# Two residual layers: normalised spectral mixing, then a normalised box filter

A Trainium2 kernel in raw Bass, and a series of changes to it. Each change is traced through the code, then its result is given.

The kernel handles eight batches of a 16-channel 512 by 512 image, held in `img` as 64 row steps over 128 partitions. In `layer0` the scalar engine normalises a row into `gp`, the tensor engine transposes it into `xt_ps` and applies a Hilbert transform from `xT` into bank 0 of `h_ps`, and `mix` multiplies by matrices that the sync queue streams into `bd`. Values are split into a high and a low half, and the products of high with high, high with low and low with high are summed in PSUM. `layer1` normalises again, forms moving row sums, applies a 15-wide band product and adds the result to `img` before the store. Each engine runs its own stream, and counting semaphores, some of them primed to 1, order the hand-offs by row number n, by chunk or by batch.

## The inputs

The reference program's inputs, by name, type and shape:

~~~text
x: float32 [8, 16, 512, 512]
L0_conv_w_real: float32 [16, 16, 3, 3]
L0_conv_w_imag: float32 [16, 16, 3, 3]
L0_conv_b_real: float32 [16]
L0_conv_b_imag: float32 [16]
~~~

## The kernel

This version passes the check below. Parts that the changes do not touch are left out, as marked.

~~~python
import itertools
from contextlib import ExitStack
import numpy as np
import concourse.bass as bass
from concourse import mybir
F32 = mybir.dt.float32
F16 = mybir.dt.float16
ALU = mybir.AluOpType
ACT = mybir.ActivationFunctionType
P = 128
B, C, H, W = 8, 16, 512, 512
HB = P // C
HL = HB // 2
HP = P // 2
T = H // HB
GROUP = 2 * HB
HALF = W // 2
NZ = 5
HZ = HALF + 8
K = 15
R = K // 2
EPS = 1e-5
CHUNK = 4
NCH = T // CHUNK
SCRATCH = 16
NDIFF = T - K
LAG = 16
NQ = W // P
BAND = P + 2 * R
BOX_SCALE = 16.0
PRIMED = 1
ROW_SCALE = 32.0
MAT_SCALE = 2048.0
TAB_SCALE = 65536.0
NS = 3
USES = [len(range(s, T // 2, NS)) for s in range(NS)]
NV = 3 * C
QUARTER = HALF // 4
NG = 4
GROUP_T = 4
REC = 12 * HP
WRAP_SCALE = 4096.0
TABLES = ["ident", "prev", "next_", "group_mean", "cosw",
          "to_virtual", "from_virtual", "stack_virtual", "low_rows", "c_mask", "trig_h", "trig_swapped", "virt_h",
          "hilbert_kernel", "wrap_h16", "ident16", "hl_mask16", "hb_mask16", "band16", "hilbert16"]
IN_DRAM = ("hilbert_kernel", "wrap_h16")
def tables():
# ... lines 48 to 57 left out
    def kern(n):
        n = np.asarray(n)
        odd = n % 2 == 1
        return np.where(odd, 2.0 / W / np.tan(np.pi * np.where(odd, n, 1) / W), 0.0)
    def split(v):
        high = v.astype(np.float16)
        return np.stack([high, (v - high).astype(np.float16)], 1)
# ... lines 65 to 94 left out
    out = {
# ... lines 96 to 108 left out
        "hilbert_kernel": np.tile(kern(np.arange(W)), (P, 1)),
# ... lines 110 to 112 left out
def build(nc, x, w_real, w_imag, b_real, b_imag, tab, bd_dram, out):
    x_v = x.rearrange("b c (s hl t) w -> b s c hl (t w)", s=2, hl=HL)
    out_v = out.rearrange("b c (s hl t) w -> b s c hl (t w)", s=2, hl=HL)
    with ExitStack() as ctx:
        def sb(name, shape, dt=F32):
            return ctx.enter_context(nc.sbuf_tensor(name, shape, dt))
        def sem(name):
            return ctx.enter_context(nc.semaphore(name))
# ... lines 121 to 166 left out
        xt_ps = ctx.enter_context(nc.psum_tensor("xt_ps", [P, 8, P], F16))
        h_ps = ctx.enter_context(nc.psum_tensor("h_ps", [P, 2, W], F32))
        p0_own = [ctx.enter_context(nc.psum_tensor(f"p0_{i}", [P, W], F32)) for i in range(3)]
        p0 = [p0_own[0][:], h_ps[:, 1], p0_own[1][:], p0_own[2][:]]
        p1 = ctx.enter_context(nc.psum_tensor("p1", [P, W], F32))
        p2 = ctx.enter_context(nc.psum_tensor("p2", [P, W], F32))
# ... lines 173 to 176 left out
        setup_chain, setup_done = sem("setup_chain"), sem("setup_done")
        vmat_spaced, vmat_in = sem("vmat_spaced"), sem("vmat_in")
        loaded = [sem(f"loaded{k}") for k in range(NCH)]
        uvw_ready, uv_summed, rows_counted = sem("uvw_ready"), sem("uv_summed"), sem("rows_counted")
# ... lines 181 to 194 left out
        bd_in = [sem(f"bd_in{s}") for s in range(NG)]
        g_done, g_split, xt_made, xt_kept, h_made, h_kept, h_split = (
            sem("g_done"), sem("g_split"), sem("xt_made"), sem("xt_kept"), sem("h_made"), sem("h_kept"),
            sem("h_split"))
        p1_half, p2_half, p0_half = sem("p1_half"), sem("p2_half"), sem("p0_half")
        mix_step = sem("mix_step")
        p1_ready, p2_ready, p0_ready = sem("p1_ready"), sem("p2_ready"), sem("p0_ready")
        t1_done, t2_done, t_added, q_done, x1_done = (sem("t1_done"), sem("t2_done"), sem("t_added"), sem("q_done"),
                                                      sem("x1_done"))
        x1_counted, half_made, x1_whole, stat_fixed = (sem("x1_counted"), sem("half_made"), sem("x1_whole"),
                                                       sem("stat_fixed"))
# ... lines 206 to 231 left out
        def parity(ap):
            return ap.rearrange("p (j two) -> p two j", two=2)
        def halves(ap):
            return ap.rearrange("p (a j) -> p a j", a=2)
# ... lines 236 to 238 left out
                def part(f):
                    return base[:, f, j].unsqueeze(1).broadcast_to([P, T, C])
                def trig(f):
                    return tb["trig_swapped" if j % 2 else "trig_h"][:, f].unsqueeze(2).broadcast_to([P, T, C])
# ... lines 243 to 250 left out
        def _(sp):
# ... lines 252 to 264 left out
            def load(b, k):
                for i in range(2):
                    sp.dma_start(img[i * HP:(i + 1) * HP, k * CHUNK:(k + 1) * CHUNK, :].rearrange("p t w -> p (t w)"),
                                 x_v[b, i, :, :, k * CHUNK * W:(k + 1) * CHUNK * W]).then_inc(loaded[k], 16)
            def store(b, j, s):
                sp.wait_ge(row_out, PRIMED + b * T + j * 2 + 2)
                for i in range(2):
                    sp.dma_start(out_v[b, i, :, :, j * (2 * W):(j + 1) * (2 * W)],
                                 ob[s][i * HP:(i + 1) * HP].rearrange("p t w -> p (t w)")).then_inc(stored[s], 16)
# ... lines 274 to 276 left out
            for k in range(3):
                sp.dma_start(vmat[k * C:(k + 1) * C, :, :].rearrange("p j m -> p (j m)"),
                             spaced16[32 * k:32 * k + C, :, :].rearrange("p j m -> p (j m)")).then_inc(vmat_in, 16)
            sp.wait_ge(vmat_in, 48)
            sp.wait_ge(setup_done, 1)
            for k in range(NCH - SCRATCH // CHUNK, NCH):
# ... lines 283 to 291 left out
            def matrices(b):
                def fetch(t, s):
                    sp.dma_start(bd_all[:, s], bd_dram[t]).then_inc(bd_in[s], 16)
                    sp.dma_start(wrap_mat[s][:], tab["wrap_h16"][t]).then_inc(bd_in[s], 16)
                sp.wait_ge(uv_summed, PRIMED + (b + 1) * NCH)
                for t in range(NG):
                    fetch(t, t)
                with sp.Fori(1, T // NG) as i:
                    for s in range(NG):
                        sp.wait_ge(p0_ready, b * T + i * NG + (PRIMED + s - NG + 1))
                        fetch(i * NG + s, s)
            def refill(b, k):
                last = (k + 1) * CHUNK - 1
                if last < T - K:
                    sp.wait_ge(moved, b * NDIFF + last + 1)
                elif last <= T - R - 2:
                    sp.wait_ge(turned, b * T + last + R + 2)
                else:
                    sp.wait_ge(row_out, PRIMED + b * T + last + 1)
                load(b + 1, k)
# ... lines 312 to 330 left out
        def _(pe):
            mm = nc.tensor.matmul
            pe.wait_ge(tab_in, 16 * len(tb))
            def group_mean(n):
                pe.wait_ge(s_mean, n)
                mm(c_ps[:, 16:17], tb["group_mean"][:], sc[:, 0:1], start=True, stop=True).then_inc(s_gmean, 1)
            def group_variance(n):
                pe.wait_ge(s_dev, n)
                mm(c_ps[:, 17:18], tb["group_mean"][:], sc[:, 3:4], start=True, stop=True).then_inc(s_gvar, 1)
            def hold():
                nc.tensor.transpose(xt_ps[:, 0, :], tb["ident16"][:], tb["ident16"][:])
            def turn(parts, rows=P):
                for l in range(2):
                    for k in range(4):
                        m = nc.tensor.transpose(xt_ps[:, 4 * l + k, 0:rows], parts[0:rows, l, k * P:(k + 1) * P],
                                                tb["ident16"][0:rows, 0:rows])
                return m
            def hilbert(dst, cols, rows=P):
                for a in range(2):
                    for half in range(2):
                        k = 2 * (1 - a) + half
                        for i, (lx, lt) in enumerate(((0, 0), (0, 1), (1, 0))):
                            m = mm(dst(a), xT[:, 4 * lx + k, 0:rows], tb["hilbert16"][:, lt, k, 0:cols],
                                   start=(half == 0 and i == 0), stop=(half == 1 and i == 2))
                return m
            def product(dst, mat, j, parts, start, stop):
                for i, (lm, lp) in enumerate(((0, 0), (0, 1), (1, 0))):
                    m = mm(dst, mat(6 * lm + j), parts(lp), start=start and i == 0, stop=stop and i == 2)
                return m
            def edge_terms(mat, rows):
                def add(c0, c1, j, z, first, last):
                    for i, (lm, lp) in enumerate(((0, 0), (0, 1), (1, 0))):
                        m = mm(c_ps[0:rows, c0:c1], mat(6 * lm + j), z(lp), start=first and i == 0,
                               stop=last and i == 2, skip_group_check=True)
                    return m
                def opp(f):
                    return lambda l: hv[l][0:rows, :, HALF + f:HALF + f + 2].rearrange("p a f -> p f a")
                def same(f):
                    return lambda l: hv[l][0:rows, ::-1, HALF + f:HALF + f + 1]
                add(0, 4, 3, opp(0), True, False)
                add(2, 6, 5, opp(2), False, False)
                add(2, 4, 2, same(2), False, False)
                return add(2, 4, 4, same(4), False, True)
            def sum_row(b, k, s, r, row, start=False, stop=False):
                if r == 0:
                    pe.wait_ge(loaded[s], b * 32 + 32)
                    pe.wait_ge(uvw_ready, b * NCH + k + 1)
                w = uvw[s % 2][:, 3 * r:3 * r + 3, :].rearrange("p j c -> p (j c)")
                m = mm(uv_ps[0:NV, :], w, img[:, row, :], start=start, stop=stop)
                if r == CHUNK - 1:
                    m.then_inc(uv_summed, 1)
            def sum_rows(b, k):
                for r in range(CHUNK):
                    sum_row(b, k, k, r, k * CHUNK + r, start=(k == 0 and r == 0),
                            stop=(k == NCH - 1 and r == CHUNK - 1))
            def front_turn(n, s):
                pe.wait_ge(g_split, PRIMED + n + 1)
                pe.wait_ge(xt_kept, PRIMED + n)
                turn(gp[s]).then_inc(xt_made, 1)
            def front_hilbert(n):
                pe.wait_ge(xt_kept, PRIMED + n + 1)
                pe.wait_ge(h_split, PRIMED + n)
                hilbert(lambda a: h_ps[:, 0, a * HALF:(a + 1) * HALF], HALF).then_inc(h_made, 1)
            def layer0(b):
                pe.wait_ge(s_scale, b * 2 + 1)
                mm(c_ps[0:NV, 18:20], tb["to_virtual"][:], sc[:, 8:10], start=True, stop=True).then_inc(s_vsum, 1)
                pe.wait_ge(kappa_made, b + 1)
                for i in range(3):
                    for f in range(3):
                        m = mm(c_tab[:, i], block_mat[:, 3 * i + f, :], kappa[:, f], start=(f == 0), stop=(f == 2))
                m.then_inc(c_made, 1)
                def vm(j):
                    return vmat[:, j, :]
                pe.wait_ge(vg_split, b + 1)
                hold()
                turn(gp[3], NV).then_inc(vxt_made, 1)
                pe.wait_ge(vxt_kept, b + 1)
                hilbert(lambda a: h_ps[0:NV, a, 0:HALF + NZ], HALF + NZ, NV).then_inc(vh_made, 1)
                front_turn(b * T, 0)
                pe.wait_ge(xt_kept, PRIMED + b * T + 1)
                pe.wait_ge(s_vscale, b + 1)
                pe.wait_ge(vh_split, b + 1)
                pe.wait_ge(c_kept, b + 1)
                hold()
                edge_terms(vm, NV)
                for pt, jg, jh in ((p1[:], 2, 3), (p2[:], 4, 5), (p0[0], 0, 1)):
                    product(pt[0:NV, :], vm, jg, lambda l: gp[3][0:NV, l, :], True, False)
                    m = product(pt[0:NV, :], vm, jh, lambda l: hv[l][:, :, 0:HALF], False, True)
                m.then_inc(v_mixed, 1)
                front_hilbert(b * T)
                front_turn(b * T + 1, 1)
                def front(i, s, first):
                    n = b * T + i * NG + s
                    if first * NG + s + 1 < T:
                        front_hilbert(n + 1)
                    if first * NG + s + 2 < T:
                        front_turn(n + 2, (s + 2) % NG)
                def mix(i, s, first):
                    n = b * T + i * NG + s
                    def low(h, j):
                        return bd[s][h * HP:(h + 1) * HP, j, :]
                    def g_part(h, l):
                        return gp[s][h * HP:(h + 1) * HP, l, :]
                    def h_part(h, l):
                        return hp[s % 2][h * HP:(h + 1) * HP, l]
                    def half_terms(bank, j, i3, half, opens, closes):
                        lm, lp = ((0, 0), (0, 1), (1, 0))[i3]
                        for own in (True, False):
                            out_half = half if own else 1 - half
                            m = mm(bank[out_half * HP:(out_half + 1) * HP, :],
                                   low(half, 6 * lm + (j if own else j + 1)),
                                   (g_part if own else h_part)(half, lp),
                                   start=opens and i3 == 0, stop=closes and i3 == 2, skip_group_check=True)
                        return m
                    pe.wait_ge(bd_in[s], 32 * (b * (T // NG) + i + 1))
                    pe.wait_ge(h_split, PRIMED + n + 1)
                    pe.wait_ge(t1_done, PRIMED + n)
                    pe.sem_inc(mix_step, 1)
                    first_half = [(p1[:], 2)] * 3 + [(p0[s], 0)] * 3 + [(p2[:], 4)] * 3
                    for r in range(10):
                        if r == 1:
                            pe.wait_ge(t2_done, PRIMED + n)
                            pe.sem_inc(mix_step, 1)
                        if r == 3 and first > 0:
                            pe.wait_ge(x1_done, PRIMED + n - (NG - 1))
                            pe.sem_inc(mix_step, 1)
                        if r < 9:
                            bank, j = first_half[r]
                            if r == 6:
                                pe.wait_ge(p2_half, n + 1)
                                pe.sem_inc(mix_step, 1)
                            m = half_terms(bank, j, r % 3, 0, r < 6, r >= 6)
                            if r == 2:
                                m.then_inc(p1_half, 1)
                            if r == 5:
                                m.then_inc(p0_half, 1)
                            if r == 8:
                                m.then_inc(p2_ready, 1)
                        if r >= 1:
                            bank, j = first_half[(r + 5) % 9]
                            if r == 4:
                                pe.wait_ge(p1_half, n + 1)
                                pe.sem_inc(mix_step, 1)
                            if r == 7:
                                pe.wait_ge(p0_half, n + 1)
                                pe.sem_inc(mix_step, 1)
                            m = half_terms(bank, j, (r - 1) % 3, 1, r <= 3, r > 3)
                            if r == 3:
                                m.then_inc(p2_half, 1)
                            if r == 6:
                                m.then_inc(p1_ready, 1)
                    if first == 0 and s == 0:
                        pe.wait_ge(v_wrap, b + 1)
                    mm(p0[s], wrap_mat[s][:], wrap_row[:], start=False, stop=True, skip_group_check=True).then_inc(p0_ready, 1)
                front(0, 0, 0)
                pe.wait_ge(v_rows, b + 1)
                mm(p0[2], tb["stack_virtual"][:], vrow[0:NV, :, :], start=True, stop=True).then_inc(v_stacked, 1)
                pe.wait_ge(v_means, b + 1)
                for j in range(3):
                    m = mm(c_ps[:, 40 + 2 * j:42 + 2 * j], tb["from_virtual"][:, j, :], vmean[:], start=True, stop=True)
# ... lines 491 to 507 left out
                def turn_row(u, *terms):
                    for k in range(NQ):
                        for i, (mat, row) in enumerate(terms):
                            m = mm(turned_ps[u % 2][:, k, :], row[:, k * P:(k + 1) * P], mat,
                                   start=(i == 0), stop=(i == len(terms) - 1))
                    m.then_inc(turned, 1)
# ... lines 514 to 518 left out
                                 (turn_mat["neg_prev"], img[:, u + T - R - 1, :]))
                    elif u < T - R:
                        pe.wait_ge(moved, b * NDIFF + u - R)
                        turn_row(u, (turn_mat["ident"], diff[u % 2]))
                    else:
                        pe.wait_ge(row_kept, b * R + u - (T - R) + 1)
                        turn_row(u, (turn_mat["next_"], kept_row[u - (T - R)]),
                                 (turn_mat["neg_ident"], img[:, u - R - 1, :]))
                def box_row(u):
                    pe.wait_ge(low_done, b * T + u + 1)
                    pe.wait_ge(row_out, PRIMED + b * T + u)
                    for k in range(NQ):
                        lo, hi = max(k * P - R, 0), min(k * P + P + R, W)
                        for l in range(2):
                            m = mm(p0[0][:, lo:hi], parts[u % 2][:, l, k, :],
                                   tb["band16"][:, lo - k * P + R:hi - k * P + R],
                                   start=(u == 0 and k == 0 and l == 0),
                                   stop=(u == T - 1 and k == NQ - 1 and l == 1), skip_group_check=True)
                    m.then_inc(banded, 1)
                pe.wait_ge(head_ready, b + 1)
                pe.wait_ge(tail_ready, b + 1)
                turn_row(0, (tb["ident"][:], head[:]), (tb["prev"][:], tail[:]))
                pe.wait_ge(mean_made, b + 1)
                mm(c_ps[:, 24:24 + C], sc[:, 24:25].broadcast_to([P, P]), mean_in[:], start=True, stop=True).then_inc(mean_spread, 1)
                pe.wait_ge(mats_ready, b * 4 + 2)
                for u in range(T):
                    if u + 1 < T:
                        if u + 1 == T - R:
                            pe.wait_ge(mats_ready, b * 4 + 4)
                        turn_step(u + 1)
                    box_row(u)
                    if follow and u >= LAG:
                        row = u - LAG
                        sum_row(b + 1, row // CHUNK, row // CHUNK, row % CHUNK, row, start=(row == 0))
                if follow:
                    for k in range((T - LAG) // CHUNK, NCH):
                        sum_rows(b + 1, k)
                    group_mean(b * 2 + 3)
                    group_variance(b * 2 + 3)
            for k in range(NCH):
                if k == NCH - SCRATCH // CHUNK:
                    pe.wait_ge(setup_done, 1)
                    pe.wait_ge(vmat_in, 48)
                sum_rows(0, k)
            group_mean(1)
            group_variance(1)
            with pe.Fori(0, B - 1) as b:
                layer0(b)
                layer1(b, True)
            layer0(B - 1)
            layer1(B - 1, False)
        @block.scalar
        def _(act):
            def copy(out_, in_):
                return nc.scalar.activation(out_, in_, ACT.Identity)
            def deviation(n):
                act.wait_ge(s_var, n)
                nc.scalar.activation(sc[:, 5:6], sc[:, 4:5], ACT.Sqrt).then_inc(s_sd, 1)
            act.wait_ge(setup_done, 1)
            with act.Fori(0, B) as b:
                deviation(b * 2 + 1)
                act.wait_ge(s_scale, b * 2 + 1)
                act.wait_ge(row_out, PRIMED + b * T)
                def normalise(i, s, first=1):
                    n = b * T + i * NG + s
                    if first > 0:
                        act.wait_ge(p0_ready, PRIMED + n - (NG - 1))
                    row = parity(img[:, i * NG + s, :])
                    act.wait_ge(g_split, PRIMED + n)
                    nc.scalar.activation(halves(gp[s][:, 0, :]), row, ACT.Identity, bias=sc[:, 9:10], scale=sc[:, 8:9])
                    nc.scalar.activation(halves(g32), row, ACT.Identity,
                                         bias=sc[:, 9:10], scale=sc[:, 8:9]).then_inc(g_done, 1)
                def keep_turned(n):
                    act.wait_ge(xt_made, n + 1)
                    act.wait_ge(h_made, PRIMED + n)
                    nc.scalar.activation(xT.rearrange("p k (s m) -> p k s m", s=2)[:, :, ::-1, :],
                                         xt_ps[:].rearrange("p k (s m) -> p k s m", s=2),
                                         ACT.Identity).then_inc(xt_kept, 1)
                def keep_hilbert(n, s, first=1):
                    act.wait_ge(h_made, PRIMED + n + 1)
                    if first * NG + s > 1:
                        act.wait_ge(p0_ready, PRIMED + n - 1)
                    nc.scalar.activation(hp[s % 2][:, 0], halves(h_ps[:, 0]), ACT.Identity,
                                         scale=1.0 / TAB_SCALE).then_inc(h_kept, 1)
                def add_half_row(n, t, s):
                    act.wait_ge(half_made, n + 1)
                    for a in range(2):
                        row = img[:, t, a:W:2]
                        ins = nc.scalar.activation(row, row, ACT.Identity, bias=half_row[:, s, a:a + 1])
                    ins.then_inc(x1_whole, 1)
                normalise(0, 0, 0)
                act.wait_ge(s_vscale, b + 1)
                act.wait_ge(uv_summed, PRIMED + (b + 1) * NCH)
                for dst in (halves(gp[3][0:NV, 0, :]), vbase[0:NV]):
                    ins = nc.scalar.activation(dst, parity(uv_ps[0:NV, :]), ACT.Identity,
                                               bias=sc[0:NV, 13:14], scale=sc[0:NV, 12:13])
                ins.then_inc(vg_done, 1)
                act.wait_ge(vxt_made, b + 1)
                copy(xT[:, :, 0:NV], xt_ps[:, :, 0:NV]).then_inc(vxt_kept, 1)
                normalise(0, 1, 0)
                act.wait_ge(vh_made, b + 1)
                nc.scalar.activation(hv[0][:, :, 0:HALF + NZ], h_ps[0:NV, :, 0:HALF + NZ],
                                     ACT.Identity, scale=1.0 / TAB_SCALE).then_inc(vh_kept, 1)
                keep_turned(b * T)
                normalise(0, 2, 0)
                keep_hilbert(b * T, 0, 0)
                keep_turned(b * T + 1)
                def slot(i, s, first):
                    n = b * T + i * NG + s
                    t = first * NG + s
                    if t + 3 < T:
                        if t == 0:
                            act.wait_ge(v_mixed, b + 1)
                        normalise(i + (s + 3) // NG, (s + 3) % NG, 0 if t + 3 < NG else 1)
                    if t + 1 < T:
                        keep_hilbert(n + 1, (s + 1) % NG, first + (s + 1) // NG)
                    if t + 2 < T:
                        keep_turned(n + 2)
                    if t == 0:
                        act.wait_ge(v_stacked, b + 1)
                        nc.scalar.activation(wrap_high[:], p0[2], ACT.Identity, scale=sc[:, 27:28]).then_inc(v_high, 1)
                    if t >= 3:
                        add_half_row(n - 3, i * NG + s - 3, (s + 1) % NG)
                for s in range(NG):
                    slot(0, s, 0)
                with act.Fori(1, T // NG - 1) as i:
                    for s in range(NG):
                        slot(i, s, 1)
# ... lines 647 to 650 left out
                deviation(b * 2 + 2)
                act.wait_ge(s_scale, b * 2 + 2)
                def scaled(out_, in_, scale, bias=None):
                    if bias is None:
                        return nc.scalar.activation(out_, in_, ACT.Identity, scale=scale)
                    return nc.scalar.activation(out_, in_, ACT.Identity, bias=bias, scale=scale)
                def high_part(u):
                    if R < u < T - R or u == 0:
                        act.wait_ge(turned, b * T + u + 1)
                    else:
                        act.wait_ge(bordered, b * (2 * R) + (u if u <= R else u - (T - R) + R + 1))
                    if u >= 2:
                        act.wait_ge(banded, b * T + u - 1)
                    copy(parts[u % 2][:, 0], turned_ps[u % 2]).then_inc(high_done, 1)
                act.wait_ge(presummed, b * 2 + 2)
                scaled(head, head, sc[:, 10:11], sc[:, 18:19]).then_inc(head_ready, 1)
                scaled(turn_mat["ident"], tb["ident"][:], sc[:, 10:11]).then_inc(mats_ready, 1)
# ... lines 668 to 676 left out
        def _(dve):
            V = nc.vector
            count = [0]
            def link(ins, s=setup_chain):
                count[0] += 1
                ins.then_inc(s, 1)
                dve.wait_ge(s, count[0])
            dve.sem_inc(uv_summed, PRIMED)
            V.memset(sc[:, 0:24], 0.0)
            V.memset(sc[:, 24:25], 1.0 / HB)
# ... lines 687 to 696 left out
            link(V.reciprocal(sc[:, 3:4], sc[:, 2:3]))
            link(V.tensor_scalar(flat[:, 0:4 * 144], flat[:, 0:4 * 144], sc[:, 3:4], MAT_SCALE, ALU.mult, ALU.mult))
            link(V.tensor_scalar(tb["cosw"][:], tb["cosw"][:], unscale, None, ALU.mult))
            link(V.tensor_scalar(sc[:, 26:27], sc[:, 3:4], MAT_SCALE * ROW_SCALE / WRAP_SCALE, None, ALU.mult))
            link(V.tensor_tensor(sc[:, 27:28], sc[:, 26:27], tb["low_rows"][:], ALU.mult))
            wr, wi = raw
            link(V.tensor_copy(aa[:, 0, 0], wr[:, :, 1]))
            link(V.tensor_copy(aa[:, 1, 0], wi[:, :, 1]))
            link(V.tensor_tensor(aa[:, 0, 1], wr[:, :, 0], wr[:, :, 2], ALU.add))
            link(V.tensor_tensor(aa[:, 1, 1], wi[:, :, 0], wi[:, :, 2], ALU.add))
            link(V.tensor_tensor(aa[:, 0, 2], wi[:, :, 0], wi[:, :, 2], ALU.subtract))
            link(V.tensor_tensor(aa[:, 1, 2], wr[:, :, 2], wr[:, :, 0], ALU.subtract))
            ar, ai = aa[:, 0], aa[:, 1]
            def combine(dst, re, im, sr, si):
                def pair(j, a, op, sign):
                    if sign > 0 or op == ALU.subtract:
                        u, v = (0, 2) if sign > 0 else (2, 0)
                        link(V.tensor_tensor(dst(j), a[..., u], a[..., v], op))
                    else:
                        link(V.scalar_tensor_tensor(dst(j), a[..., 0], -1.0, a[..., 2], ALU.mult, ALU.subtract))
                link(V.tensor_scalar(dst(0), re[..., 1], float(sr), None, ALU.mult))
                link(V.tensor_scalar(dst(1), im[..., 1], float(-si), None, ALU.mult))
                pair(2, re, ALU.add, sr)
                pair(3, im, ALU.add, -si)
                pair(4, im, ALU.subtract, si)
                pair(5, re, ALU.subtract, sr)
            combine(lambda j: base[:, :, j], ar, ai, 1, 1)
            dve.sem_inc(base_ready, 1)
            row_matrices(V, link, scratch, range(0, 4))
            for blk, krow, col, swap, sr, si in ((0, 0, 1, False, 1, 1), (0, 0, 2, True, 1, -1),
                                                 (1, 2, 0, False, 1, 1), (2, 2, 0, True, -1, 1)):
                rows = slice(32 * blk, 32 * blk + C)
                re, im = (a[rows, :, krow] for a in (vraw[::-1] if swap else vraw))
                combine(lambda j: spaced[rows, j, col * C:(col + 1) * C], re, im, sr, si)
            link(V.tensor_copy(spaced16[:, 0:6], spaced))
            V.tensor_tensor(spaced16[:, 6:12], spaced, spaced16[:, 0:6], ALU.subtract).then_inc(vmat_spaced, 1)
            link(V.tensor_scalar(bcol[:, 1:2], bcol[:, 1:2], -1.0, None, ALU.mult))
            for i, j in enumerate((3, 5, 0)):
                for f in range(3):
                    link(V.tensor_tensor(block_mat[:, 3 * i + f, :].rearrange("p (s c h) -> p s c h", s=2, h=HL),
                                         base[:, f, j].unsqueeze(1).unsqueeze(3).broadcast_to([P, 2, C, HL]),
                                         tb["hb_mask16"][:].rearrange("p (s c h) -> p s c h", s=2, h=HL), ALU.mult))
            for primed in (t1_done, t2_done, t_added, q_done, x1_done, g_split, xt_kept, h_made, h_split, p0_ready,
                           row_out, *stored):
                dve.sem_inc(primed, PRIMED)
            def count_row(b, t):
                if t % CHUNK == 0:
                    dve.wait_ge(loaded[t // CHUNK], b * 32 + 32)
                V.bn_stats(stat[:, t, :], img[:, t, :]).then_inc(rows_counted, 1)
            for t in range(T // 4):
                count_row(0, t)
            dve.wait_ge(pool_matrices, 6 * 2)
            V.memset(sc[:, 16:17], 0.0).then_inc(setup_done, 1)
            rest = iter(range(T // 4, T))
            for g in range(T // GROUP_T):
                if g >= 2:
                    dve.wait_ge(bd_stored[g % 2], 16 * (g // 2))
                rows = slice(g * GROUP_T, (g + 1) * GROUP_T)
                V.tensor_tensor(stage[g % 2][:, 0:GROUP_T * REC].rearrange("p (q c h) -> p q c h", c=C, h=HL),
                                smat[:, rows].rearrange("p t j o -> p (t j) o").unsqueeze(3)
                                .broadcast_to([P, 12 * GROUP_T, C, HL]),
                                tb["hl_mask16"][:].unsqueeze(1).unsqueeze(1).broadcast_to([P, 12 * GROUP_T, C, HL]),
                                ALU.mult).then_inc(bd_made, 1)
                for t in itertools.islice(rest, 3):
                    count_row(0, t)
            links = [0]
            def statistics(n, b):
                def lk(ins):
                    links[0] += 1
                    ins.then_inc(chain, 1)
                    dve.wait_ge(chain, b * LINKS + links[0])
                V.memset(sc[:, 19:20], 0.0)
                V.bn_aggr(sc[:, 0:2], stat[:].rearrange("p t s -> p (t s)")).then_inc(s_mean, 1)
                dve.wait_ge(s_gmean, n)
                dve.wait_ge(s_mean, n)
                lk(V.tensor_copy(sc[:, 6:7], c_ps[:, 16:17]))
                lk(V.tensor_tensor(sc[:, 2:3], sc[:, 0:1], sc[:, 6:7], ALU.subtract))
                V.scalar_tensor_tensor(sc[:, 3:4], sc[:, 2:3], sc[:, 2:3], sc[:, 1:2],
                                       ALU.mult, ALU.add).then_inc(s_dev, 1)
                dve.wait_ge(s_gvar, n)
                V.tensor_scalar(sc[:, 4:5], c_ps[:, 17:18], EPS, None, ALU.add).then_inc(s_var, 1)
                dve.wait_ge(s_sd, n)
                dve.wait_ge(s_var, n)
                lk(V.reciprocal(sc[:, 7:8], sc[:, 5:6]))
                lk(V.scalar_tensor_tensor(sc[:, 11:12], sc[:, 7:8], sc[:, 7:8], sc[:, 4:5], ALU.mult, ALU.mult))
# ... lines 782 to 791 left out
            LINKS = 2 * 8 + 11
            def layer0(b):
                links[0] = 0
                def lk(ins):
                    links[0] += 1
                    ins.then_inc(chain, 1)
                    dve.wait_ge(chain, b * LINKS + links[0])
# ... lines 799 to 849 left out
                def low_hilbert(n, s):
                    dve.wait_ge(h_kept, n + 1)
                    V.scalar_tensor_tensor(hp[s % 2][:, 1], halves(h_ps[:, 0]), 1.0 / TAB_SCALE, hp[s % 2][:, 0],
                                           ALU.mult, ALU.subtract).then_inc(h_split, 1)
                low_hilbert(b * T, 0)
                dve.wait_ge(v_high, b + 1)
# ... lines 856 to 869 left out
                def wave_terms(n, t, s, first):
                    t1, t2 = term_row[s % 2]
                    if first * NG + s > 1:
                        dve.wait_ge(t_added, PRIMED + n - 1)
                    dve.wait_ge(p1_ready, n + 1)
                    for a in range(2):
                        ins = V.scalar_tensor_tensor(t1[:, a, :], p1[:, a * HALF:(a + 1) * HALF],
                                                     bias_c[:, 1, t, 1 - a:2 - a], cosw[:, a, :],
                                                     ALU.subtract, ALU.mult)
                    ins.then_inc(t1_done, 1)
                    dve.wait_ge(p2_ready, n + 1)
                    for a in range(2):
                        ins = V.scalar_tensor_tensor(t2[:, a, :], p2[:, a * HALF:(a + 1) * HALF],
                                                     bias_c[:, 0, t, 1 - a:2 - a], sinw[:, a, :],
                                                     ALU.add, ALU.mult)
                    ins.then_inc(t2_done, 1)
                def finish_row(n, t, s, first):
                    dve.wait_ge(q_done, PRIMED + n + 1)
                    dve.wait_ge(p0_ready, PRIMED + n + 1)
                    V.scalar_tensor_tensor(parity(img[:, t, :]), halves(p0[s]), unscale, q_row[s % 2],
                                           ALU.mult, ALU.add).then_inc(x1_done, 1)
                    dve.wait_ge(x1_done, PRIMED + n + 1)
                    V.bn_stats(stat[:, t, :], img[:, t, :]).then_inc(x1_counted, 1)
                    if first * NG + s >= NG:
                        dve.wait_ge(x1_whole, n - (NG - 1))
                    dve.wait_ge(x1_counted, n + 1)
                    V.scalar_tensor_tensor(half_row[:, s, :], stat[:, t, 1:6:3], -0.5, known[:, t, :],
                                           ALU.mult, ALU.add).then_inc(half_made, 1)
                def slot(i, s, first):
                    n = b * T + i * NG + s
                    t = first * NG + s
                    if t >= 1:
                        wave_terms(n - 1, i * NG + s - 1, (s - 1) % NG, first - (s < 1))
                    if t + 1 < T:
                        low_hilbert(n + 1, (s + 1) % NG)
                    if t >= 2:
                        finish_row(n - 2, i * NG + s - 2, (s - 2) % NG, first - (s < 2))
# ... lines 907 to 924 left out
                def low_part(u):
                    dve.wait_ge(high_done, b * T + u + 1)
                    V.tensor_tensor(parts[u % 2][:, 1], turned_ps[u % 2], parts[u % 2][:, 0],
                                    ALU.subtract).then_inc(low_done, 1)
                def border(u):
                    dve.wait_ge(turned, b * T + u + 1)
                    first, op = (0, ALU.add) if u <= R else (HP + HL - 1, ALU.subtract)
                    edge_cols = turned_ps[u % 2][:, :, first:first + HP - HL + 1:HL]
                    V.tensor_tensor(edge_cols, edge_cols, mean_row[:].unsqueeze(1).broadcast_to([P, NQ, C]),
                                    op).then_inc(bordered, 1)
                def add_box(u):
                    j = u // 2
                    if u % 2 == 0:
                        dve.wait_ge(stored[j % NS], PRIMED + 32 * (b * USES[j % NS] + j // NS))
                    dve.wait_ge(banded, b * T + u + 1)
                    V.scalar_tensor_tensor(ob[j % NS][:, u % 2, :], p0[0], 1.0 / (K * K * BOX_SCALE), img[:, u, :],
                                           ALU.mult, ALU.add).then_inc(row_out, 1)
# ... lines 942 to 966 left out
        def _(pool):
            G = nc.gpsimd
# ... lines 969 to 971 left out
            def sum_weights(b, k):
                pool.wait_ge(uv_summed, PRIMED + b * NCH + max(k - 1, 0))
                rows = tb["virt_h"][:, k * CHUNK:(k + 1) * CHUNK, :].rearrange("p t j -> p (t j)")
                G.tensor_tensor(uvw[k % 2][:, :, 0:C], rows.unsqueeze(2).broadcast_to([P, 12, C]),
                                tb["c_mask"][:].unsqueeze(1).broadcast_to([P, 12, C]),
                                ALU.mult).then_inc(uvw_ready, 1)
            pool.wait_ge(base_ready, 1)
            made = [0]
            def link(ins):
                made[0] += 1
                ins.then_inc(pool_matrices, 1)
                sum_weights(0, made[0] - 1)
                pool.wait_ge(pool_matrices, made[0])
            row_matrices(G, link, scratch_g, range(4, 6))
            pool.wait_ge(setup_done, 1)
            def layer0(b):
                def split_g(n, s):
                    pool.wait_ge(g_done, n + 1)
                    G.tensor_tensor(gp[s][:, 1, :], g32, gp[s][:, 0, :], ALU.subtract).then_inc(g_split, 1)
                def add_terms(n, t, s, first):
                    q = q_row[s % 2]
                    if first * NG + s > 1:
                        pool.wait_ge(x1_done, PRIMED + n - 1)
                    pool.wait_ge(t2_done, PRIMED + n + 1)
                    G.tensor_tensor(q, term_row[s % 2][0], term_row[s % 2][1], ALU.add).then_inc(t_added, 1)
                    pool.wait_ge(t_added, PRIMED + n + 1)
                    G.tensor_tensor(q, q, parity(img[:, t, :]), ALU.add).then_inc(q_done, 1)
                def presum(n, t):
                    total, links = (head, head_chain) if t <= R else (tail, tail_chain)
# ... lines 1001 to 1011 left out
                def slot(i, s, first, sum_t=None):
                    n = b * T + i * NG + s
                    t = first * NG + s
                    if t + 3 < T:
                        split_g(n + 3, (s + 3) % NG)
                    if t >= 1:
                        add_terms(n - 1, i * NG + s - 1, (s - 1) % NG, first - (s < 1))
                    if sum_t is not None:
                        presum(b * T + sum_t, sum_t)
# ... lines 1021 to 1036 left out
                def difference(u):
                    if u >= R + 3:
                        pool.wait_ge(turned, b * T + u - 1)
                    G.tensor_tensor(diff[u % 2], img[:, u + R, :], img[:, u - R - 1, :],
                                    ALU.subtract).then_inc(moved, 1)
# ... lines 1042 to 1056 left out
_INS = ["x", "L0_conv_w_real", "L0_conv_w_imag", "L0_conv_b_real", "L0_conv_b_imag"]
def kernel(**inputs):
# ... lines 1059 to 1062 left out
    for name in _INS:
        a = np.ascontiguousarray(inputs[name])
        arrays[f"in_{name}"] = a
        args.append(nc.dram_tensor(f"in_{name}", a.shape, mybir.dt.from_np(a.dtype), kind="ExternalInput").ap())
    tab = {}
    for name, a in tables().items():
        arrays[f"tab_{name}"] = a
        tab[name] = nc.dram_tensor(f"tab_{name}", a.shape, mybir.dt.from_np(a.dtype), kind="ExternalInput").ap()
    bd_dram = nc.dram_tensor("bd_dram", (T, P, REC), F16, kind="Internal").ap()
    out = nc.dram_tensor("out_0", (B, C, H, W), F32, kind="ExternalOutput").ap()
# ... lines 1073 to 1076 left out
~~~

## The check

Each version is built for the chip and then run in the instruction-level simulator with its race detector on. The run must end, and the outputs must be finite and agree with the reference within bounds. A version can fail by a data race (a PSUM bank conflict among them), a semaphore race, a deadlock, NaN or inf, wrong values, a read of memory that it has not written, or a refusal by the build. The simulator fills memory that was never written with NaN and refuses most reads of bytes that still belong to an earlier tile.

## Change 1, to the kernel above

~~~diff
--- before.py
+++ after.py
@@ -409,9 +409,9 @@
                 front_turn(b * T, 0)
                 pe.wait_ge(xt_kept, PRIMED + b * T + 1)
                 pe.wait_ge(s_vscale, b + 1)
+                hold()
                 pe.wait_ge(vh_split, b + 1)
                 pe.wait_ge(c_kept, b + 1)
-                hold()
                 edge_terms(vm, NV)
                 for pt, jg, jh in ((p1[:], 2, 3), (p2[:], 4, 5), (p0[0], 0, 1)):
                     product(pt[0:NV, :], vm, jg, lambda l: gp[3][0:NV, l, :], True, False)
@@ -590,12 +590,12 @@
                                          bias=sc[:, 9:10], scale=sc[:, 8:9]).then_inc(g_done, 1)
                 def keep_turned(n):
                     act.wait_ge(xt_made, n + 1)
-                    act.wait_ge(h_made, PRIMED + n)
+                    act.wait_ge(h_made, n)
                     nc.scalar.activation(xT.rearrange("p k (s m) -> p k s m", s=2)[:, :, ::-1, :],
                                          xt_ps[:].rearrange("p k (s m) -> p k s m", s=2),
                                          ACT.Identity).then_inc(xt_kept, 1)
                 def keep_hilbert(n, s, first=1):
-                    act.wait_ge(h_made, PRIMED + n + 1)
+                    act.wait_ge(h_made, n + 1)
                     if first * NG + s > 1:
                         act.wait_ge(p0_ready, PRIMED + n - 1)
                     nc.scalar.activation(hp[s % 2][:, 0], halves(h_ps[:, 0]), ACT.Identity,
~~~

The change lowers the `h_made` thresholds in `keep_turned` and `keep_hilbert` by `PRIMED`, and moves the second `hold()` of `layer0` above the waits on `vh_split` and `c_kept`. Two things are to be checked: whether the `h_made` count at each wait means that `front_hilbert` has finished with `xT` and `h_ps`, and whether `edge_terms` stays ordered after `vh_split` and `c_kept`.

`front_hilbert(n)` ends in `.then_inc(h_made, 1)`, and `h_made` is still in the list raised by `dve.sem_inc(primed, PRIMED)`, so the count is n + 2 once `front_hilbert(n)` has finished. For `xT`, `keep_turned(n)` also waits for `xt_made` at n + 1. `front_turn(n)` raises it and is issued after `front_hilbert(n - 1)`, and the Trainium skill's TensorE page has matmuls complete in program order, so `xT` is safe.

`h_ps` is not. `keep_hilbert(b * T, 0, 0)` in batch 0 now waits for 1, which priming alone supplies, and its index test skips the `p0_ready` wait. It reads `halves(h_ps[:, 0])`, 128 partitions by 512 columns. The virtual rows' `hilbert` has filled only `h_ps[0:NV, a, 0:HALF + NZ]`, 48 partitions by 261 columns. After `keep_turned(0)` the tensor engine still has 12 matmuls of `edge_terms` and 18 of `product` before `front_hilbert(0)`, and the scalar engine waits for none of them before that read.

`edge_terms` still follows both of its waits. The scalar engine reads parts of `h_ps` that have not been written yet.

Verdict: it reads memory that it has not written, or goes out of bounds.

Result: the version read memory that it had not written, or went out of bounds.

~~~text
RuntimeError: Attempt to read data for psum tensor h_ps (id: 2) accessed memory that's partially uninitialized
~~~

## Change 2, to the kernel above

~~~diff
--- before.py
+++ after.py
@@ -409,9 +409,9 @@
                 front_turn(b * T, 0)
                 pe.wait_ge(xt_kept, PRIMED + b * T + 1)
                 pe.wait_ge(s_vscale, b + 1)
+                hold()
                 pe.wait_ge(vh_split, b + 1)
                 pe.wait_ge(c_kept, b + 1)
-                hold()
                 edge_terms(vm, NV)
                 for pt, jg, jh in ((p1[:], 2, 3), (p2[:], 4, 5), (p0[0], 0, 1)):
                     product(pt[0:NV, :], vm, jg, lambda l: gp[3][0:NV, l, :], True, False)
@@ -590,12 +590,12 @@
                                          bias=sc[:, 9:10], scale=sc[:, 8:9]).then_inc(g_done, 1)
                 def keep_turned(n):
                     act.wait_ge(xt_made, n + 1)
-                    act.wait_ge(h_made, PRIMED + n)
+                    act.wait_ge(h_made, n)
                     nc.scalar.activation(xT.rearrange("p k (s m) -> p k s m", s=2)[:, :, ::-1, :],
                                          xt_ps[:].rearrange("p k (s m) -> p k s m", s=2),
                                          ACT.Identity).then_inc(xt_kept, 1)
                 def keep_hilbert(n, s, first=1):
-                    act.wait_ge(h_made, PRIMED + n + 1)
+                    act.wait_ge(h_made, n + 1)
                     if first * NG + s > 1:
                         act.wait_ge(p0_ready, PRIMED + n - 1)
                     nc.scalar.activation(hp[s % 2][:, 0], halves(h_ps[:, 0]), ACT.Identity,
@@ -736,7 +736,7 @@
                     link(V.tensor_tensor(block_mat[:, 3 * i + f, :].rearrange("p (s c h) -> p s c h", s=2, h=HL),
                                          base[:, f, j].unsqueeze(1).unsqueeze(3).broadcast_to([P, 2, C, HL]),
                                          tb["hb_mask16"][:].rearrange("p (s c h) -> p s c h", s=2, h=HL), ALU.mult))
-            for primed in (t1_done, t2_done, t_added, q_done, x1_done, g_split, xt_kept, h_made, h_split, p0_ready,
+            for primed in (t1_done, t2_done, t_added, q_done, x1_done, g_split, xt_kept, h_split, p0_ready,
                            row_out, *stored):
                 dve.sem_inc(primed, PRIMED)
             def count_row(b, t):
~~~

The change removes `h_made` from the primed semaphores, lowers its thresholds in `keep_turned` and `keep_hilbert` by `PRIMED`, and moves a `hold()` above the waits on `vh_split` and `c_kept`. Two things are to be checked: whether every wait on `h_made` names the count its `front_hilbert` reaches from zero, and whether `edge_terms` stays ordered after `vh_split` and `c_kept`.

Each `front_hilbert(n)` adds one to `h_made` on the last matmul of its `hilbert`, and n rises by one per row across batches. From zero the count is n once `front_hilbert(n - 1)` is done and n + 1 once `front_hilbert(n)` is done. `keep_turned(n)` waits for n before overwriting `xT`, and `keep_hilbert(n)` waits for n + 1 before reading `h_ps[:, 0]`. Count and thresholds drop by the same 1, so each wait names the same matmul. For row 64, the first of batch 1, they are 64 and 65. For row 0, `keep_turned` waits for 0, and `act.wait_ge(vh_made, b + 1)` above it covers the virtual rows' reads of `xT`.

`hold()` reads only `ident16` and writes `xt_ps[:, 0, :]`; the wait for `xt_kept` at `PRIMED + b * T + 1` still precedes it. The waits on `vh_split` and `c_kept` now stand directly before `edge_terms`. The Trainium skill's TensorE page lets only weight loads run ahead while matmuls keep program order. The weights here are `vmat`, complete since the setup wait on `vmat_in`; `hv` is the moving operand, so it is read after both waits.

Verdict: it passes the check.

Result: the version passed the check.

## Change 3, to the kernel above

~~~diff
--- before.py
+++ after.py
@@ -590,7 +590,7 @@
                                          bias=sc[:, 9:10], scale=sc[:, 8:9]).then_inc(g_done, 1)
                 def keep_turned(n):
                     act.wait_ge(xt_made, n + 1)
-                    act.wait_ge(h_made, PRIMED + n)
+                    act.wait_ge(h_made, n)
                     nc.scalar.activation(xT.rearrange("p k (s m) -> p k s m", s=2)[:, :, ::-1, :],
                                          xt_ps[:].rearrange("p k (s m) -> p k s m", s=2),
                                          ACT.Identity).then_inc(xt_kept, 1)
~~~

The change lowers the `h_made` threshold in `keep_turned` by `PRIMED` and leaves the one in `keep_hilbert` as it was. Two things are to be checked: whether `front_hilbert(n - 1)` has finished reading `xT` before each `keep_turned(n)` overwrites it, and whether `keep_turned(b * T)` at the start of a batch follows the last read of `xT` by the virtual rows' `hilbert`.

`h_made` starts at `PRIMED` = 1 and is PRIMED + n once `front_hilbert(n - 1)` has finished; `keep_turned(n)` now asks for one less. Within a batch, the scalar engine issues `keep_hilbert(n - 1)` before `keep_turned(n)`: `keep_hilbert(b * T, 0, 0)` precedes `keep_turned(b * T + 1)`, and `slot` calls `keep_hilbert(n + 1, ...)` before `keep_turned(n + 2)`. That `keep_hilbert(n - 1)` waits for PRIMED + (n - 1) + 1 = PRIMED + n, the very count dropped. The Trainium skill's TensorE page gives the scalar queue strict FIFO order, so the overwrite of `xT` cannot pass that wait.

At the start of a batch the virtual rows' `hilbert` reads `xT[:, 4 * lx + k, 0:rows]` and raises `vh_made` on its last matmul. The same page has matmuls complete in program order, so this count covers all 12 of its matmuls and the previous batch's `front_hilbert` of row 63, issued earlier. `act.wait_ge(vh_made, b + 1)` stands before the copy into `hv[0]`, and `keep_turned(b * T)` follows that copy on the same queue. Each overwrite of `xT` still comes after its last reader.

Verdict: it passes the check.

Result: the version passed the check.
